# A change to a kernel

A Trainium2 kernel in Tile. Each change is traced through the code before it is run; then its result is given, and at the end why.

## The inputs

The reference program's inputs, by name, type and shape:

~~~text
L0_attn_x: float32 [1, 4096, 256]
L0_attn_Wq: float32 [256, 256]
L0_attn_bq: float32 [256]
L0_attn_Wk: float32 [256, 256]
L0_attn_bk: float32 [256]
L0_attn_Wv: float32 [256, 256]
L0_attn_bv: float32 [256]
L0_attn_Wo: float32 [256, 256]
L0_attn_bo: float32 [256]
L0_attn_dp_w1: float32 [256, 128]
L0_attn_dp_b1: float32 [128]
L0_attn_ln_g: float32 [128]
L0_attn_ln_b: float32 [128]
L0_attn_dp_w2: float32 [128, 1]
L0_attn_dp_b2: float32 [1]
L0_attn_g_w1: float32 [1, 16]
L0_attn_g_b1: float32 [16]
L0_attn_g_w2: float32 [16, 1]
L0_attn_g_b2: float32 [1]
L0_ffn_w_shared_in: float32 [256, 512]
L0_ffn_w_shared_out: float32 [256, 256]
L0_ffn_w1_shared: float32 [256, 512]
L0_ffn_w2: float32 [8, 256, 256]
L0_ffn_w_gate: float32 [256, 8]
L0_ffn_gate_bias: float32 [8]
L0_c: float32 [1, 256]
L0_wmod: float32 [256, 1536]
L1_attn_Wq: float32 [256, 256]
L1_attn_Wk: float32 [256, 256]
L1_attn_Wv: float32 [256, 256]
L1_attn_Wb: float32 [256, 4]
L1_attn_Wgamma: float32 [256, 4]
L1_attn_rot_logit: float32 [4]
L1_attn_conv_q: float32 [256, 4]
L1_attn_conv_k: float32 [256, 4]
L1_attn_conv_v: float32 [256, 4]
L1_attn_o_norm_w: float32 [64]
L1_attn_Wo: float32 [256, 256]
L1_attn_frac_conv_w: float32 [4, 256, 2]
L1_attn_frac_gate_w: float32 [256, 1]
L1_attn_frac_gate_b: float32 [1]
L1_attn_mixer_norm_w: float32 [256]
L1_ffn_weight_q: int8 [256, 256]
L1_ffn_weight_scale: float32 [256]
L1_ffn_bias: float32 [256]
L1_c: float32 [1, 256]
L1_wmod: float32 [256, 1536]
~~~

## The kernel

This version passes the check below. Parts that the changes do not touch are left out, as marked.

~~~python
from contextlib import ExitStack
import concourse.bass as bass
import concourse.tile as tile
from concourse import mybir
from concourse._compat import with_exitstack
F32 = mybir.dt.float32
F32R = mybir.dt.float32r
BF16 = mybir.dt.bfloat16
I8 = mybir.dt.int8
I32 = mybir.dt.int32
AF = mybir.ActivationFunctionType
ALU = mybir.AluOpType
AX = mybir.AxisListType
PSUM = bass.MemoryType.PSUM
P = 128
S = 4096
C = 256
NT = S // P
NB = S // 512
# ... lines 20 to 22 left out
AHEAD = 4
HIGH = -4096
# ... lines 25 to 29 left out
C_QK = 0
C_KQ = C_QK + P
C_N = C_KQ + P
# ... lines 33 to 45 stand in the diff
    a, b = i[:, None], i[None, :]
    chunk = (a // 32) == (b // 32)
    k = np.zeros((P, K_N), np.float32)
    k[:, K_ID : K_ID + P] = np.eye(P)
# ... lines 50 to 59 left out
    ang = np.arange(S, dtype=f)[:, None] * freq[None, :]
# ... lines 61 to 83 left out
class _Net:
    def __init__(self, ctx, tc, a, out):
        self.ctx, self.tc, self.nc, self.a, self.out = ctx, tc, tc.nc, a, out
        self.n = 0
    def t(self, pool, shape, tag, dt=F32, bufs=None):
        self.n += 1
        more = {} if bufs is None else {"bufs": bufs}
        return pool.tile(shape, dt, tag=tag, name=f"{tag}_{self.n}", **more)
# ... lines 92 to 95 left out
    def cols(self, pool, vec, n, tag):
# ... lines 97 to 107 left out
    def mm(self, out, lhsT, rhs, start=True, skip=False):
        self.tc.keep_in_program_order(
            self.nc.tensor.matmul(out, lhsT, rhs, start=start, stop=True, skip_group_check=skip)
        )
# ... lines 112 to 116 left out
        self.ident = self.k[:, K_ID : K_ID + P]
# ... lines 118 to 121 left out
    def modulations(self, wp, pp):
# ... lines 123 to 134 left out
        eye = self.ident.unsqueeze(1)
        self.mods = [{}, {}]
        def load(layer, two):
            cols = slice(512 * two, 512 * two + 512)
            src = self.a[f"L{layer}_wmod"].rearrange("(k p) n -> p k n", p=P)
            nc.sync.dma_start(out=wms[layer][:, :, cols], in_=src[:, :, cols])
        def made(layer, two):
# ... lines 142 to 145 left out
            for n, name in enumerate((("sa", "ca"), ("ga", "sb"), ("cb", "gb"))[two]):
                row = ps[:, C * n : C * n + C]
# ... lines 148 to 150 left out
                col = self.t(cp, [P, 2], f"{name}{layer}")
                own = self.o[:, 26, :].rearrange("p (k q) -> p k q", k=2)
# ... lines 153 to 161 left out
                if layer == 1 and name in ("sb", "cb"):
                    wide = self.t(cp, [P, C], f"{name}r")
# ... lines 164 to 176 left out
    def attention(self):
# ... lines 178 to 183 left out
        dp = self.ctx.enter_context(tc.tile_pool(name="halves", bufs=1, space=bass.MemoryType.DRAM))
# ... lines 185 to 187 left out
        for at in (C_QK, C_KQ):
# ... lines 189 to 196 left out
        with ExitStack() as c:
# ... lines 198 to 205 left out
            self.early = e(tc.tile_pool(name="early", bufs=2))
# ... lines 207 to 228 left out
        steps, need, first, order, ahead = self.steps, self.need, self.first, self.order, self.ahead
# ... lines 230 to 240 left out
        values, tail = None, None
        later, count = [], 0
# ... lines 243 to 271 left out
        cols = slice(0, S) if b is None else slice(512 * b, 512 * (b + 1))
# ... lines 273 to 280 left out
        cols = slice(512 * T, 512 * (T + 1))
# ... lines 282 to 289 left out
    def attn_inputs(self):
        nc, tc, a = self.nc, self.tc, self.a
        gate = self.t(self.ctx_attn, [P, NT], "gate")
        with tc.tile_pool(name="aw", bufs=1) as wp, tc.tile_pool(name="ain", bufs=2) as ip, tc.tile_pool(
# ... lines 294 to 365 left out
                def by_channel(k):
                    ps = self.t(pp, [P, 512], "ps")
                    for s in range(4):
                        self.tp(ps[:, s * P : (s + 1) * P], x4[:, s, k * P : (k + 1) * P], self.ident)
                    nc.scalar.activation(
                        hT[:, k, :], ps, AF.Identity, bias=m["sa"][:, k : k + 1], scale=m["ca"][:, k : k + 1]
                    )
# ... lines 373 to 393 left out
                def gates():
                    pg = self.t(pp, [P, 4], "ps")
                    for s in range(4):
                        self.mm(pg[:, s : s + 1], more["g16"][:, s * P : (s + 1) * P], gw2)
                    self.dv(nc.vector.tensor_copy(glog[:, 4 * b : 4 * b + 4], pg))
# ... lines 399 to 473 left out
    def values(self, n):
        return self.vall[:, n, 0 : 16 * 17].rearrange("p (h d) -> p h d", d=17)[:, :, 0:16]
    def maxima(self, g, T, k):
# ... lines 477 to 479 left out
        pieces = []
        def add(pair, tiles, reduced, masked=False):
# ... lines 482 to 531 left out
        def halves():
            nm = self.t(self.rowp, [P, 4, 4], "nm")
            self.dv(nc.vector.tensor_reduce(nm, mx[:, :, :, 0 : 2 + T], AX.X, ALU.max, negate=True))
            hi = pad[:, :, 0, :]
# ... lines 536 to 553 left out
    def weighted(self, g, T):
# ... lines 555 to 561 left out
        def times_values(n, es, half):
            parts, at = [], 0
# ... lines 564 to 566 left out
            if len(parts) == 1:
                j, lo, w, at = parts[0]
                parts = [(j, lo, w // 2, at), (j, lo + w // 2, w // 2, at + w // 2)]
            some = parts[: len(parts) // 2] if half == 0 else parts[len(parts) // 2 :]
            for i, (j, lo, w, at) in enumerate(some):
                for h in range(4):
                    head = 17 * (4 * g + h)
                    self.mm(
# ... lines 575 to 578 left out
                        skip=True,
# ... lines 580 to 585 left out
        def logits(n, es, pair):
# ... lines 587 to 592 left out
            for j, lo, w in units[n]:
                for par, ps in enumerate(pss):
                    rows = slice(64 * par, 64 * par + 50)
                    self.mm(
# ... lines 597 to 600 left out
                        skip=masked,
# ... lines 602 to 607 left out
        for n in range(len(units)):
            es = []
            yield (
                [lambda n=n, es=es, pair=pair: logits(n, es, pair) for pair in range(2)],
                lambda half, n=n, es=es: times_values(n, es, half),
# ... lines 613 to 615 left out
        ps = self.t(self.ps_m, [P, 2, 512], "m")
# ... lines 617 to 631 left out
    def mixture(self):
        nc, tc = self.nc, self.tc
        with ExitStack() as c:
            e = c.enter_context
            self.mw = e(tc.tile_pool(name="mw", bufs=1))
            self.ms = e(tc.tile_pool(name="ms", bufs=2))
            self.xp = e(tc.tile_pool(name="mx", bufs=3))
            self.pa = e(tc.tile_pool(name="mpa", bufs=4, space=PSUM))
            self.pb = e(tc.tile_pool(name="mpb", bufs=4, space=PSUM))
            self.xd = self.t(self.dram, [NB, P, 4, C], "xd")
            self.xs = {0: self.t(self.xp, [P, 4, C], "x")}
            self.load_x(1)
            self.w["2"] = [self.t(self.mw, [P, 2, 8, C], f"w2{k}", F32R) for k in range(2)]
            so = self.t(self.mw, [P, 2, C], "wso")
            nc.sync.dma_start(out=so, in_=self.w["so"])
            self.w["so"] = so
            for n, f in enumerate(self.before_experts(0)):
                f()
# ... lines 650 to 656 stand in the diff
                ahead = self.before_experts(b + 1) if b + 1 < NB else []
                slots = [0, 0, 1, 2, 3, 5, 7, 7, 9, 10, 10, 11, 12, 13, 14, 15, 16, 17]
                for n, f in enumerate(self.experts(b)):
# ... lines 660 to 744 stand in the diff
        self.dv(nc.vector.tensor_scalar(cut.bitcast(I32), full.bitcast(I32), HIGH, None, ALU.bitwise_and))
        nc.scalar.copy(high, cut)
        self.dv(nc.gpsimd.tensor_tensor(low, full, cut, ALU.subtract))
    def mixture_vectors(self):
        nc, a, cp = self.nc, self.a, self.const
        m = self.mods[0]
# ... lines 751 to 757 left out
        def kept(to, src, shape, op, by):
            t = self.t(self.early, [P, 512], "full")
            flat = t[:, 0 : shape[0] * shape[1]]
            wide = flat.rearrange("p (k n) -> p k n", k=shape[0])
            nc.sync.dma_start(out=wide, in_=src)
            nc.gpsimd.tensor_tensor(wide, wide, by.unsqueeze(1).to_broadcast([P, *shape]), op)
            nc.sync.dma_start(out=to, in_=wide)
# ... lines 765 to 767 left out
        xs = a["L0_attn_x"].rearrange("o (n p) c -> p (o n) c", p=P)
        for n in (0, 2):
            kept(x0[:, n : n + 2, :], xs[:, n : n + 2, :], (2, C), ALU.add, bo)
    def mixture_early(self):
# ... lines 772 to 776 left out
        pieces = []
# ... lines 778 to 782 left out
    def split(self, src, high, low):
        nc = self.nc
        full = self.t(self.early, [P, 512], "full")
        nc.sync.dma_start(out=full, in_=src)
        cut = self.t(self.early, [P, 512], "cut")
# ... lines 788 to 790 left out
    def split_expert(self, pool, k, e):
        nc, w = self.nc, self.w
        src = self.a["L0_ffn_w2"][e : e + 2, k * P : (k + 1) * P, :].rearrange("e p c -> p e c")
        full = self.t(pool, [P, 512], "full")
        nc.sync.dma_start(out=full.rearrange("p (e c) -> p e c", e=2), in_=src)
        gb2 = self.mods[0]["gb"].unsqueeze(1).to_broadcast([P, 2, C])
        wide = full.rearrange("p (e c) -> p e c", e=2)
        nc.vector.tensor_tensor(wide, wide, gb2, ALU.mult)
        cut = self.t(pool, [P, 512], "cut")
# ... lines 800 to 803 left out
    def before_experts(self, b):
        nc, sp, w, m = self.nc, self.ms, self.w, self.mods[0]
        x4 = self.xs[b]
        oT = self.t(sp, [P, 2, 512], "oT", bufs=1)
        hT = self.t(sp, [P, 2, 512], "hT", bufs=1)
# ... lines 809 to 818 left out
        xn = self.t(sp, [P, 4, C], "xn", bufs=1)
# ... lines 820 to 829 left out
        def projected(half):
# ... lines 831 to 835 left out
            two = slice(2 * half, 2 * half + 2)
# ... lines 837 to 852 left out
        def by_channel(k):
            ps = self.t(self.pa, [P, 512], "a")
            for s in range(4):
                self.tp(ps[:, s * P : (s + 1) * P], xn[:, s, k * P : (k + 1) * P], self.ident)
            nc.scalar.activation(
                hT[:, k, :], ps, AF.Identity, bias=m["sb"][:, k : k + 1], scale=m["cb"][:, k : k + 1]
            )
            self.halves(hT[:, k], hs[:, 0, k], hs[:, 1, k])
        def wide(t):
            return t.unsqueeze(2).to_broadcast([P, 4, 8])
        def gate():
            pg = self.t(self.pa, [P, 4, 8], "a")
# ... lines 865 to 904 left out
        def hidden(i, hc, second):
            sums[second] = ps = self.t(self.pa, [P, 512], "a")
            cols = slice(second * C + hc * P, second * C + (hc + 1) * P)
            products = [(k, wi, hi) for k in range(2) for wi, hi in ((0, 0), (0, 1), (1, 0))]
# ... lines 909 to 919 left out
        pieces = [
# ... lines 921 to 936 left out
    def experts(self, b):
# ... lines 938 to 940 left out
        pieces = []
# ... lines 942 to 946 left out
        def pair(x, rows, s, ep):
            ps = self.t(self.pb, [P, 2, C], "b")
            products = [(k, hi, wi) for k in range(2) for hi, wi in ((0, 0), (0, 1), (1, 0))]
# ... lines 950 to 962 left out
        for s in range(4):
            x, rows = self.xs[b][:, s, :], slice(s * P, (s + 1) * P)
            pieces.append(lambda x=x, rows=rows: shared(x, rows))
            for ep in range(4):
                pieces.append(lambda x=x, rows=rows, s=s, ep=ep: pair(x, rows, s, ep))
        return pieces
    def layer1(self):
        nc, tc, a = self.nc, self.tc, self.a
        with ExitStack() as c:
            e = c.enter_context
            self.wp = wp = e(tc.tile_pool(name="lw", bufs=1))
            self.sp = e(tc.tile_pool(name="ls", bufs=2))
            self.kept = e(tc.tile_pool(name="lk", bufs=KEPT))
            self.xp = e(tc.tile_pool(name="lx", bufs=4))
            self.dp = e(tc.tile_pool(name="ld", bufs=2, space=bass.MemoryType.DRAM))
# ... lines 978 to 987 stand in the diff
                nc.gpsimd.memset(u, 0.0)
# ... lines 989 to 999 stand in the diff
            ahead = 0.0
            for at in back:
                if at is not None:
                    alone(at)
                ahead += RATE
                while ahead >= 1.0:
                    next(front, None)
                    ahead -= 1.0
    def stream(self, parts):
        waiting = []
        def later(n, f, quiet=False):
            waiting.append([n, f, quiet])
        def due(step):
            for w in waiting:
                w[0] -= step
            while any(w[0] <= 0 for w in waiting):
                w = next(w for w in waiting if w[0] <= 0)
# ... lines 1017 to 1020 left out
        for at in parts(later):
            yield at
            yield from due(1)
        while waiting:
            yield from due(1)
    def layer1_weights(self):
        nc, a, wp = self.nc, self.a, self.wp
        m = self.mods[1]
# ... lines 1029 to 1031 left out
        w["bg"] = self.t(wp, [P, 2, 9], "bg")
        for src, lo, hi in (("Wb", 0, 4), ("Wgamma", 4, 8), ("frac_gate_w", 8, 9)):
            nc.sync.dma_start(
                out=w["bg"][:, :, lo:hi], in_=a["L1_attn_" + src].rearrange("(k p) n -> p k n", p=P)
            )
        w["bgb"] = self.t(wp, [P, 9], "bgb")
        nc.vector.memset(w["bgb"], 0.0)
# ... lines 1039 to 1054 stand in the diff
        w["unmix"] = self.t(wp, [P, 4], "unmix")
        nc.vector.tensor_scalar(w["unmix"], w["mix"], -1.0, 1.0, ALU.mult, ALU.add)
        w["o"] = self.weight(wp, a["L1_attn_Wo"], C, "Wo")
        onw = self.t(wp, [P, 1], "onw")
        for half in range(2):
            nc.sync.dma_start(
                out=onw[64 * half : 64 * half + 64, :],
# ... lines 1062 to 1068 left out
        words = self.t(self.sp, [P, 2, C // 4], "gs", I32)
# ... lines 1070 to 1073 left out
        for k in range(2):
            ps = self.t(self.pf, [P, C], "f", BF16)
# ... lines 1076 to 1079 left out
            nc.vector.tensor_copy(w["qT"][:, k, :], ps)
        w["wsg"] = self.rows(wp, a["L1_ffn_weight_scale"], C, "wsg")
        nc.vector.tensor_tensor(w["wsg"], w["wsg"], m["gb"], ALU.mult)
# ... lines 1083 to 1104 stand in the diff
    def norm_block(self, b):
        nc, sp = self.nc, self.sp
        x4 = self.xs[b]
        st = self.t(sp, [P, 4, 6], "nst")
        mv = self.t(sp, [P, 4, 2], "nmv")
        rs = self.t(sp, [P, 4], "nrs")
        nm = self.t(sp, [P, 4], "nnm")
        def statistics(ss):
            for s in ss:
                self.dv(nc.vector.bn_stats(st[:, s, :], x4[:, s, :]))
            for s in ss:
                self.dv(nc.vector.bn_aggr(mv[:, s, :], st[:, s, :]))
        def roots():
            ve = self.t(sp, [P, 4], "nve")
            self.dv(nc.vector.tensor_scalar(ve, mv[:, :, 1], LN_EPS, None, ALU.add))
            nc.gpsimd.tensor_tensor(rs, ve, self.mhalf[:, 0:4], ALU.pow)
        def apply():
            self.dv(nc.vector.scalar_tensor_tensor(nm, mv[:, :, 0], -1.0, rs, ALU.mult, ALU.mult))
            self.xn = xn = self.t(sp, [P, 4, C], "nxn", bufs=1)
            for s in range(4):
                nc.scalar.activation(
                    xn[:, s, :], x4[:, s, :], AF.Identity, bias=nm[:, s : s + 1], scale=rs[:, s : s + 1]
                )
        return [lambda: statistics((0, 1)), lambda: statistics((2, 3)), roots, apply]
    def tp(self, out, src, ident):
        self.tc.keep_in_program_order(self.nc.tensor.transpose(out, src, ident))
    def dv(self, ins):
        self.tc.keep_in_program_order(ins)
    def mma(self, out, lhsT, rhs, k, n):
# ... lines 1134 to 1158 stand in the diff
        )
# ... lines 1160 to 1166 stand in the diff
        yield None
        gc = self.t(sp, [P, 4, 4, 4], "gc", bufs=1)
        for s in range(4):
            nc.gpsimd.tensor_tensor(
                gc[:, s],
                bg[:, s, 4:8].unsqueeze(2).to_broadcast([P, 4, 4]),
                w["masks"][:, D_CH : D_CH + 4].unsqueeze(1).to_broadcast([P, 4, 4]),
                ALU.mult,
            )
        self.blocks[b] = blk = {"bg": bg, "trig": trig}
# ... lines 1177 to 1213 stand in the diff
            turn = blk["trig"][:, s, 32 * z : 32 * z + 32].unsqueeze(1).to_broadcast([P, 4, 32])
            nc.gpsimd.tensor_tensor(cs[:, z], turn, mix, ALU.mult)
        rot = self.t(sp, [P, 2, 4, 64], "rot")
        for h in range(4):
            nc.scalar.activation(rot[:, :, h, :], qk[:, :, h, :], AF.Identity, scale=w["unmix"][:, h : h + 1])
        by = [self.t(sp, [P, 8, 32, 2], f"by{z}", bufs=1) for z in range(2)]
        rot8 = rot.rearrange("p i h d -> p (i h) d")
        kept["rot"] = rot
        def turning():
            for z in range(2):
                self.dv(
                    nc.vector.tensor_tensor(
                        by[z].rearrange("p (i h) f two -> p i (h f) two", i=2),
                        qk.rearrange("p i h (f two) -> p i (h f) two", two=2),
                        cs[:, z]
                        .rearrange("p h f -> p (h f)")
                        .unsqueeze(1)
# ... lines 1231 to 1235 left out
        def turned():
            t = self.t(sp, [P, 8, 64], "turned", bufs=1)
            self.dv(
                nc.vector.tensor_tensor(t[:, :, 0:32], by[0][:, :, :, 0], by[1][:, :, :, 1], ALU.subtract)
            )
            self.dv(nc.vector.tensor_tensor(t[:, :, 32:64], by[1][:, :, :, 0], by[0][:, :, :, 1], ALU.add))
            self.dv(nc.vector.tensor_tensor(rot8, rot8, t, ALU.add))
            kept["sq"] = t
            nc.scalar.activation(t, rot8, AF.Square)
        def lengths():
            ss = self.t(sp, [P, 8], "ss")
            self.dv(nc.vector.tensor_reduce(ss, kept.pop("sq"), AX.X, ALU.add))
# ... lines 1248 to 1252 left out
            for h in range(4):
                nc.scalar.activation(kk[:, h, :], rot[:, 1, h, :], AF.Identity, scale=rk[:, h : h + 1])
        later(1, turning, quiet=True)
# ... lines 1256 to 1289 stand in the diff
        def mixed():
            self.dv(nc.vector.scalar_tensor_tensor(mixer, mixer, rg, w["gmw"], ALU.mult, ALU.mult))
            x = self.xs[b][:, s, :]
# ... lines 1293 to 1299 stand in the diff
        ps = self.t(self.pf, [P, 2, 2, P], "f")
        for src, out in ((kept["rot"][:, 0], ps[:, 0]), (kept["kk"], ps[:, 1])):
            for pair in range(2):
                self.tp(
                    out[:, pair, :],
                    src[:, 2 * pair : 2 * pair + 2, :].rearrange("p h d -> p (h d)"),
                    self.ident,
                )
        nc.scalar.copy(qT, ps[:, 0])
        nc.scalar.copy(kT, ps[:, 1])
        kept.update(qT=qT, kT=kT)
    def products(self, n, later):
        nc, sp, kept = self.nc, self.sp, self.tiles[n]
        b, t = divmod(n, 4)
        if t == 0:
            self.Ls = self.t(sp, [P, 32, 32], "Ls")
        beta = self.blocks[b]["bg"][:, t, 0:4]
        ps = [self.t(self.pf, [P, 2, P], "f") for _ in range(2)]
        for pair in range(2):
            for par in range(2):
                rows = slice(64 * par, 64 * par + 64)
                self.mm(ps[par][:, pair, :], kept["kT"][rows, pair, :], kept["kT"][rows, pair, :])
        L = self.t(sp, [P, 4, P], "L", bufs=1)
        for h in range(4):
            pair, par = divmod(h, 2)
            nc.scalar.activation(L[:, h, :], ps[par][:, pair, :], AF.Identity, scale=beta[:, h : h + 1])
        flat = self.t(self.dp, [32 * 513], "dL")
        dL = flat[0 : 32 * 512].rearrange("(i c h j) -> i c h j", c=4, h=4, j=32)
        diagonal = flat.rearrange("(i z) -> i z", z=513)[:, 0:512].rearrange("i (c h z) -> i c h z", c=4, h=4)
        for c in range(4):
            at = slice(32 * c, 32 * c + 32)
            nc.sync.dma_start(out=dL[:, c], in_=L[at, :, at])
        for c in range(4):
            nc.sync.dma_start(out=diagonal[:, c, :, 0:1], in_=beta[32 * c : 32 * c + 32, :].unsqueeze(2))
        for e in range(2):
            at = 64 * e + 16 * t
            nc.sync.dma_start(out=self.Ls[at : at + 16], in_=dL.rearrange("i c h j -> (c h) i j"))
        if t == 3:
            self.solve(b, later)
    def solve(self, b, later):
        nc, sp, Ls = self.nc, self.sp, self.Ls
        T = self.t(sp, [P, 16, 32], "T", bufs=1)
        nc.gpsimd.memset(T, 0.0)
        for e in range(2):
            half = slice(64 * e, 64 * e + 64)
# ... lines 1345 to 1348 left out
        def column(j):
# ... lines 1350 to 1360 left out
            self.dv(nc.vector.tensor_tensor(below, below, step[:, 0:m, 0:n], ALU.subtract))
        def last():
            column(30)
            dU = self.t(self.dp, [4, 4, 4, 32, 32], "dU")
# ... lines 1365 to 1369 left out
            for t in range(4):
                for c in range(4):
                    at = slice(32 * c, 32 * c + 32)
                    nc.sync.dma_start(
                        out=self.U[(4 * b + t) % 6][at, :, at], in_=dU[t, c].rearrange("h j r -> j h r")
                    )
# ... lines 1376 to 1382 stand in the diff
        self.columns = self.columns[n:]
    def backs(self, later):
        for n in range(NT):
            if n == 0:
                self.from_inverse(0)
                yield 0
            yield from self.scan(n, later)
            for at, f, quiet in (
# ... lines 1391 to 1405 left out
        nc, kept = self.nc, self.tiles[n]
        U = self.U[n % 6]
        ps = self.t(self.pf, [P, 4, P], "f")
# ... lines 1409 to 1418 left out
    def scan(self, n, later):
        nc, sp, kept = self.nc, self.sp, self.tiles[n]
        u, wT, gm = kept["u"], kept["w"], self.blocks[n // 4]["gm"][:, n % 4]
        kept["states"] = []
        kept["ut"] = ut = self.t(sp, [P, 4, 64], "ut")
        for c in range(4):
            rows = slice(32 * c, 32 * c + 32)
            state = self.state
            kept["states"].append(state)
            pw = self.t(self.pw, [P, 2, 512], "w")
            for pair in range(2):
                for par in range(2):
                    half = slice(64 * par, 64 * par + 64)
                    self.mm(pw[rows, par, 64 * pair : 64 * pair + 64], wT[half, pair, rows], state[half, pair, :])
            gs = self.t(sp, [P, 2, 64], "gs")
            for pair in range(2):
# ... lines 1435 to 1441 stand in the diff
                    u[rows].rearrange("p (a b) d -> p a b d", b=2),
                    pw[rows, :, 0:128].rearrange("p b (a d) -> p a b d", d=64),
                    ALU.subtract,
# ... lines 1445 to 1447 left out
            yield b if (c == 2 and n + 1 < NT) else None
            if c == 2 and n + 1 < NT:
                self.from_inverse(n + 1)
                yield None
            for pair in range(2):
                for par in range(2):
                    h = 2 * pair + par
                    self.mm(
                        pw[64 * par : 64 * par + 64, 0, 128 + 64 * pair : 192 + 64 * pair],
                        kept["kk"][rows, h, :],
# ... lines 1458 to 1464 stand in the diff
                )
            )
            yield None
    def weights(self, n):
        nc, kept = self.nc, self.tiles[n]
        ps = [self.t(self.pf, [P, 2, P], "f") for _ in range(2)]
        for pair in range(2):
            for par in range(2):
                rows = slice(64 * par, 64 * par + 64)
                self.mm(ps[par][:, pair, :], kept["kT"][rows, pair, :], kept["qT"][rows, pair, :])
        self.solving()
        kept["A"] = A = self.t(self.sp, [P, 4, P], "A")
        mask = self.w["masks"][:, D_INC : D_INC + P].unsqueeze(1).to_broadcast([P, 2, P])
        for par, ps in enumerate(ps):
# ... lines 1479 to 1481 left out
    def outputs(self, n):
        nc, sp, kept = self.nc, self.sp, self.tiles[n]
        po = self.t(self.pw, [P, 2, 512], "o")
        for c in range(4):
            rows = slice(32 * c, 32 * c + 32)
            for pair in range(2):
                for par in range(2):
                    half = slice(64 * par, 64 * par + 64)
# ... lines 1490 to 1499 left out
        for h in range(4):
            pair, par = divmod(h, 2)
            self.mm(
# ... lines 1503 to 1506 left out
                skip=True,
# ... lines 1508 to 1512 left out
        nc, sp, kept = self.nc, self.sp, self.tiles[n]
# ... lines 1514 to 1522 left out
        self.dv(nc.vector.scalar_tensor_tensor(os_, os_, 1.0 / 64, kept["eps"], ALU.mult, ALU.add))
        kept["ro"] = self.power(sp, os_, 4, "ro")
    def normed_outputs(self, n):
        nc, kept = self.nc, self.tiles[n]
# ... lines 1527 to 1536 left out
        nc, kept = self.nc, self.tiles[n]
        ps = self.t(self.pf, [P, 2, P], "f")
# ... lines 1539 to 1544 left out
        kept = self.tiles[n]
# ... lines 1546 to 1549 left out
        nc, sp, kept = self.nc, self.sp, self.tiles[n]
# ... lines 1551 to 1560 left out
        nc, sp, kept, m = self.nc, self.sp, self.tiles[n], self.mods[1]
# ... lines 1562 to 1568 left out
        self.dv(nc.vector.tensor_reduce(am, y, AX.X, ALU.max, apply_absolute_value=True))
# ... lines 1570 to 1572 left out
        nc, sp, kept = self.nc, self.sp, self.tiles[n]
# ... lines 1574 to 1581 left out
        nc, kept = self.nc, self.tiles[n]
        ps = self.t(self.pf, [P, 2, P], "f", BF16)
# ... lines 1584 to 1588 left out
        kept = self.tiles[n]
# ... lines 1590 to 1593 left out
        nc, kept = self.nc, self.tiles.pop(n)
# ... lines 1595 to 1602 left out
def two_layers(ctx: ExitStack, tc: tile.TileContext, a: dict, out: bass.AP):
    net = _Net(ctx, tc, a, out)
    net.setup()
    net.dram = ctx.enter_context(tc.tile_pool(name="kept", bufs=1, space=bass.MemoryType.DRAM))
    net.right = ExitStack()
    net.o = net.t(net.right.enter_context(tc.tile_pool(name="heads", bufs=1, side="right")), [P, NT, C], "o")
    net.keys = net.right.enter_context(tc.tile_pool(name="keys", bufs=1, side="right"))
    with tc.tile_pool(name="attn", bufs=1) as ap_:
# ... lines 1611 to 1614 left out
_OUTS = [((1, S, C), "float32")]
# ... lines 1616 to 1630 left out
    shape, dtype = _OUTS[0]
# ... lines 1632 to 1636 left out
~~~

## The check

Each version is built for the chip and then run in the instruction-level simulator with its race detector on. The run must end, and the outputs must be finite and agree with the reference within bounds. A version can fail by a data race, a semaphore race, a deadlock, NaN or inf, wrong values, a read of memory that it has not written, or a refusal by the build. The simulator fills memory that was never written with NaN and refuses most reads of bytes that still belong to an earlier tile. Tile gives a tile its slot at its first write; tiles of one tag take their slots in the order in which the code first writes them, while other ready work may be reordered; a deadlock over slots is found when the kernel is built. The race detector takes semaphore waits and drains, with what follows from them, as order. Queue order serves between TensorE's matmuls and transposes, except in the row-tile case below; on another engine it does not order a compute instruction's write after an earlier compute instruction's read, whatever the distance. It also counts as data races, when nothing orders them, two engines on one PSUM bank and 32-partition quadrant, reads included; two matmuls from different row tiles of one tiling mode into one bank and quadrant; and two Pool instructions in which different Q7 cores both read or both write the same 16 partitions, the cores being counted from each operand's start partition. A wait on an engine's compute instruction covers its earlier compute instructions. Most reads of SBUF or PSUM bytes last written under another tensor's name are refused, padding included.

## Change 1, to the kernel above

~~~diff
--- before.py
+++ after.py
@@ -33,13 +33,10 @@
 D_INC = 0
 D_CH = D_INC + P
 D_N = D_CH + 4
-LEAD = 21
-RATE = 48 / 60
-KEPT = 9
-A_N = 4 * 2 * 2 * 512
-B_W = {3: 384, 2: 384, 1: 384, 0: 256}
-B_AT = {3: A_N, 2: A_N + 4 * 384, 1: A_N + 8 * 384, 0: A_N + 12 * 384}
-W_N = A_N + 12 * 384 + 4 * 256
+LEAD = 10
+RATE = 35 / 60
+KEPT = 10
+KINDS = ("q", "k", "v", "m")
 def _constants():
     import numpy as np
     i = np.arange(P)
@@ -650,7 +647,8 @@
                 if 9 <= n < 13:
                     for k in range(2):
                         self.split_expert(self.ms, k, 2 * (n - 9))
-            taps = self.taps_in_weights()
+            self.taps_by_row()
+            pieces = []
             for b in range(NB):
                 if b + 2 < NB:
                     self.load_x(b + 2)
@@ -660,85 +658,82 @@
                     f()
                     while ahead and slots[-len(ahead)] <= n:
                         ahead.pop(0)()
-                    if b and n in (1, 4, 8) and taps:
-                        taps.pop(0)()
+                    if n % 2 and pieces:
+                        pieces.pop(0)()
                 nc.sync.dma_start(out=self.xd[b], in_=self.xs.pop(b))
                 if b == NB - 2:
                     self.right.close()
-                    self.taps = self.t(
-                        self.ctx.enter_context(tc.tile_pool(name="taps", bufs=1, side="right")),
-                        [P, W_N],
-                        "taps",
-                        F32R,
-                    )
-                    for at in range(0, W_N, 1728):
-                        nc.sync.dma_start(
-                            out=self.taps[:, at : at + 1728].bitcast(F32), in_=self.td[:, at : at + 1728]
-                        )
+                    pieces = self.front_weights()
     def load_x(self, b):
         self.xs[b] = x4 = self.t(self.xp, [P, 4, C], "x")
         xs = self.a["L0_attn_x"].rearrange("o (n p) c -> p (o n) c", p=P)
         self.nc.sync.dma_start(out=x4, in_=xs[:, 4 * b : 4 * b + 4, :])
-    def taps_in_weights(self):
-        nc, a, dp = self.nc, self.a, self.dram
-        self.td = td = self.t(dp, [P, W_N], "td")
-        taps = self.t(self.mw, [P, 3 * C, 4], "taps")
-        wide = self.t(self.mw, [P, 2, 3 * C], "wqkv")
-        for i, name in enumerate("qkv"):
-            cols = slice(C * i, C * i + C)
+    def taps_by_row(self):
+        nc, a = self.nc, self.a
+        self.rows_of = {}
+        for name in "qkv":
+            self.rows_of[name] = t = self.t(self.mw, [P, C, 4], "taps" + name)
             nc.sync.dma_start(
-                out=taps[:, cols, :].rearrange("p c t -> p (c t)"),
+                out=t.rearrange("p c t -> p (c t)"),
                 in_=a["L1_attn_conv_" + name].rearrange("c t -> (c t)").partition_broadcast(P),
             )
+        self.rows_of["m"] = t = self.t(self.mw, [P, C, 2], "tapsm")
+        for i in range(4):
             nc.sync.dma_start(
-                out=wide[:, :, cols], in_=a["L1_attn_W" + name].rearrange("(k p) n -> p k n", p=P)
-            )
-        fw = self.t(self.mw, [P, 4, 2, 2], "fw")
+                out=t[32 * i : 32 * i + 32].rearrange("p c t -> p (c t)"),
+                in_=a["L1_attn_frac_conv_w"][i].rearrange("c t -> (c t)").partition_broadcast(32),
+            )
+        self.fw = fw = self.t(self.mw, [P, 4, 2, 2], "fw")
         nc.sync.dma_start(
             out=fw.rearrange("p i k t -> p (i k) t"),
             in_=a["L1_attn_frac_conv_w"].rearrange("i (k p) t -> p (i k) t", p=P),
         )
-        own = self.t(self.mw, [P, 2], "own")
-        self.dv(nc.vector.tensor_tensor(own, fw[:, 0, :, 1], fw[:, 1, :, 1], ALU.add))
-        for i in (2, 3):
-            self.dv(nc.vector.tensor_tensor(own, own, fw[:, i, :, 1], ALU.add))
-        self.dv(nc.vector.tensor_scalar(own, own, 2.0, None, ALU.add))
-        pieces = []
-        def kept(full, outs):
-            _, n, width = full.shape
-            cut = self.t(self.ms, [P, 512], "cut")[:, 0 : n * width].rearrange("p (n w) -> p n w", n=n)
+    def front_weights(self):
+        nc, tc, a = self.nc, self.tc, self.a
+        fp = self.fp = self.ctx.enter_context(tc.tile_pool(name="front", bufs=1, side="right"))
+        self.fx = self.ctx.enter_context(tc.tile_pool(name="shifts", bufs=3, side="right"))
+        self.wqkv = wqkv = self.t(fp, [P, 2, 2, 3 * C], "wqkv", F32R)
+        self.cw = cw = {kind: self.t(fp, [P, 8, 32], "cw" + kind) for kind in KINDS}
+        self.own = own = self.t(fp, [P, 2, P], "own")
+        self.rows_d = {}
+        zero = self.t(fp, [P, 2, 8], "zero")
+        nc.gpsimd.memset(zero, 0.0)
+        for kind in KINDS:
+            ahead = 8 if kind == "m" else 3
+            self.rows_d[kind] = d = self.t(self.dram, [C, ahead + S], "d" + kind)
+            nc.sync.dma_start(
+                out=d[:, 0:ahead].rearrange("(k p) n -> p k n", p=P), in_=zero[:, :, 0:ahead]
+            )
+        def projection(i, name):
+            full = self.t(self.ms, [P, 512], "full")
+            wide = full.rearrange("p (k n) -> p k n", k=2)
+            nc.sync.dma_start(out=wide, in_=a["L1_attn_W" + name].rearrange("(k p) n -> p k n", p=P))
+            cut = self.t(self.ms, [P, 512], "cut")
             self.dv(nc.vector.tensor_scalar(cut.bitcast(I32), full.bitcast(I32), HIGH, None, ALU.bitwise_and))
-            self.dv(nc.gpsimd.tensor_tensor(full, full, cut, ALU.subtract))
-            for half, of in enumerate((cut, full)):
-                for i in range(n):
-                    nc.sync.dma_start(out=td[:, outs[half][i] : outs[half][i] + width], in_=of[:, i, :])
-        def queries_keys(t, k):
-            full = self.t(self.ms, [P, 512], "full").unsqueeze(1)
-            self.dv(
-                nc.vector.tensor_tensor(full[:, 0], wide[:, k, 0:512], taps[:, 0:512, t], ALU.mult)
-            )
-            kept(full, [[512 * (4 * t + 2 * half + k)] for half in range(2)])
-        def values(t):
-            full = self.t(self.ms, [P, 512], "full").rearrange("p (k n) -> p k n", k=2)
-            by = taps[:, 512:768, t].unsqueeze(1).to_broadcast([P, 2, C])
-            self.dv(nc.vector.tensor_tensor(full, wide[:, :, 512:768], by, ALU.mult))
-            outs = [
-                [B_AT[t] + B_W[t] * (2 * half + k) + (P if k == 0 and t else 0) for k in range(2)]
-                for half in range(2)
-            ]
-            kept(full, outs)
-        def mixer(t):
-            full = self.t(self.ms, [P, 512], "full")[:, 0:C].rearrange("p (k n) -> p k n", k=2)
+            cols = slice(C * i, C * i + C)
+            two = cut.rearrange("p (k n) -> p k n", k=2)
+            nc.scalar.copy(wqkv[:, 0, :, cols], two)
+            self.dv(nc.gpsimd.tensor_tensor(wqkv[:, 1, :, cols], wide, two, ALU.subtract))
+        def taps(kind):
+            for t in range(4):
+                at = slice(32 * t, 32 * t + 32)
+                row = self.rows_of[kind][at, :, 0 if kind == "m" else t].rearrange("p (g c) -> p g c", c=32)
+                eye = self.ident[at, at].unsqueeze(1).to_broadcast([32, 8, 32])
+                self.dv(nc.vector.tensor_tensor(cw[kind][at], row, eye, ALU.mult))
+        def unshifted():
+            col = self.t(self.ms, [P, 2], "own")
+            fw = self.fw
+            self.dv(nc.vector.tensor_tensor(col, fw[:, 0, :, 1], fw[:, 1, :, 1], ALU.add))
+            for i in (2, 3):
+                self.dv(nc.vector.tensor_tensor(col, col, fw[:, i, :, 1], ALU.add))
+            self.dv(nc.vector.tensor_scalar(col, col, 2.0, None, ALU.add))
             for k in range(2):
-                col = own[:, k : k + 1] if t == 3 else fw[:, 2 - t, k, 0:1]
-                self.dv(nc.vector.tensor_scalar(full[:, k], self.ident, col, None, ALU.mult))
-            kept(full, [[B_AT[t] + B_W[t] * (2 * half + k) + C * k for k in range(2)] for half in range(2)])
-        for t in range(4):
-            pieces += [lambda t=t, k=k: queries_keys(t, k) for k in range(2)]
-            pieces.append(lambda t=t: values(t))
-            if t:
-                pieces.append(lambda t=t: mixer(t))
-        return pieces
+                self.dv(nc.vector.tensor_scalar(own[:, k, :], self.ident, col[:, k : k + 1], None, ALU.mult))
+        return (
+            [lambda i=i, name=name: projection(i, name) for i, name in enumerate("qkv")]
+            + [lambda kind=kind: taps(kind) for kind in KINDS]
+            + [unshifted]
+        )
     def halves(self, full, high, low):
         nc = self.nc
         cut = self.t(self.ms, [P, 512], "cut")
@@ -978,10 +973,8 @@
             self.pf = e(tc.tile_pool(name="lf", bufs=4, space=PSUM))
             self.pw = e(tc.tile_pool(name="lpw", bufs=1, space=PSUM))
             self.layer1_weights()
-            self.hT = self.t(wp, [P, 2, 8 + 512], "hT")
-            self.hh = self.t(wp, [P, 2, 2, 8 + 512], "hh", F32R)
-            nc.gpsimd.memset(self.hT[:, :, 0:8], 0.0)
-            nc.gpsimd.memset(self.hh[:, :, :, 0:8].bitcast(F32), 0.0)
+            self.hT = self.t(wp, [P, 2, 512], "hT")
+            self.hh = self.t(wp, [P, 2, 2, 512], "hh", F32R)
             self.load_block(0)
             self.U = [self.t(wp, [P, 4, P], f"U{i}") for i in range(6)]
             for u in self.U:
@@ -989,11 +982,13 @@
             self.state = self.t(self.sp, [P, 2, 64], "S", bufs=7)
             nc.vector.memset(self.state, 0.0)
             self.tiles, self.blocks, self.solved, self.columns = {}, {}, 0, []
+            self.shifts, self.conv = {}, {}
+            self.loaded = self.convolved = self.projected_to = 0
             front, back = self.stream(self.fronts), self.stream(self.backs)
             def alone(b):
                 while self.solved < b + 1:
                     next(front, None)
-                    self.solving()
+                    self.solving(3)
             alone(0)
             for _ in range(LEAD):
                 next(front, None)
@@ -1039,16 +1034,6 @@
         nc.sync.dma_start(out=w["bgb"][:, 8:9], in_=a["L1_attn_frac_gate_b"].partition_broadcast(P))
         w["ones"] = self.t(wp, [P, P], "ones")
         nc.gpsimd.memset(w["ones"], 1.0)
-        fw = self.t(wp, [P, 2, 2], "fw")
-        for i in range(2):
-            nc.sync.dma_start(
-                out=fw[:, i, :],
-                in_=a["L1_attn_frac_conv_w"][2 + i, :, 0].rearrange("(k p) -> p k", p=P),
-            )
-        w["far"] = self.t(wp, [P, 2, 2, P], "far")
-        for i in range(2):
-            for k in range(2):
-                nc.vector.tensor_scalar(w["far"][:, i, k, :], self.ident, fw[:, i, k : k + 1], None, ALU.mult)
         rl = self.rows(wp, a["L1_attn_rot_logit"], 4, "rl")
         w["mix"] = self.t(wp, [P, 4], "mix")
         nc.scalar.activation(w["mix"], rl, AF.Sigmoid)
@@ -1083,22 +1068,36 @@
         w["bgo"] = self.rows(wp, a["L1_ffn_bias"], C, "bgo")
         nc.vector.tensor_tensor(w["bgo"], w["bgo"], m["gb"], ALU.mult)
     def fronts(self, later):
-        nc = self.nc
         for f in self.norm_block(0):
             f()
+        for k in range(2):
+            yield from self.by_channels(0, k)
+        yield from self.gates(0, later)
+        yield from self.project(0)
         for b in range(NB):
-            yield from self.project(b, later)
+            more = b + 1 < NB
             for s in range(4):
-                if s == 2 and b + 1 < NB:
+                n = 4 * b + s
+                parts = self.mix(b, s, later)
+                for kinds in ("qk", "vm"):
+                    if s in (0, 2):
+                        for kind in kinds:
+                            self.convolve(b, s // 2, kind)
+                            yield None
+                    next(parts)
+                    yield None
+                later(3, lambda n=n: self.keys_by_channel(n))
+                later(4, lambda n=n: self.products(n, later))
+                if s == 1 and more:
                     self.load_block(b + 1)
-                    for k, f in enumerate(self.norm_block(b + 1)):
-                        later(4 + 2 * k, f, quiet=True)
-                yield from self.convolve(b, s, later)
-                n = 4 * b + s
-                later(4, lambda n=n: self.by_channel(n))
-                later(6, lambda n=n: self.products(n, later))
-            nc.gpsimd.tensor_copy(self.hT[:, :, 0:8], self.hT[:, :, 512:520])
-            nc.gpsimd.tensor_copy(self.hh[:, :, :, 0:8], self.hh[:, :, :, 512:520])
+                    for at, f in zip((1, 2, 3, 5), self.norm_block(b + 1)):
+                        later(at, f, quiet=True)
+                if s == 2 and more:
+                    for k in range(2):
+                        yield from self.by_channels(b + 1, k)
+            if more:
+                yield from self.gates(b + 1, later)
+                yield from self.project(b + 1)
     def load_block(self, b):
         self.xs[b] = x4 = self.t(self.xp, [P, 4, C], "x")
         self.nc.sync.dma_start(out=x4, in_=self.xd[b])
@@ -1134,25 +1133,35 @@
         self.tc.keep_in_program_order(
             self.nc.tensor.matmul(out, lhsT, rhs, start=(k == 0), stop=(k == n - 1))
         )
-    def project(self, b, later):
-        nc, w, m, sp = self.nc, self.w, self.mods[1], self.sp
+    def load_shifts(self):
+        while self.loaded < min(self.convolved + 3, self.projected_to):
+            self.load_shift(*divmod(self.loaded // 4, 2), KINDS[self.loaded % 4])
+            self.loaded += 1
+    def load_shift(self, b, h, kind):
+        xs = self.t(self.fx, [P, 8, 256], "shifts")
+        self.shifts[kind] = xs
+        rows = self.rows_d[kind].rearrange("(g c) n -> c g n", c=32)
+        for i in range(4):
+            at = 512 * b + 256 * h + (8 - 2**i if kind == "m" else i)
+            self.nc.sync.dma_start(out=xs[32 * i : 32 * i + 32], in_=rows[:, :, at : at + 256])
+    def by_channels(self, b, k):
+        nc, m, sp = self.nc, self.mods[1], self.sp
         xn, hT, hh = self.xn, self.hT, self.hh
-        for k in range(2):
-            ps = self.t(self.pf, [P, 512], "f")
-            for s in range(4):
-                self.tp(ps[:, s * P : (s + 1) * P], xn[:, s, k * P : (k + 1) * P], self.ident)
-            nc.scalar.activation(
-                hT[:, k, 8:520], ps, AF.Identity, bias=m["sa"][:, k : k + 1], scale=m["ca"][:, k : k + 1]
-            )
-            cut = self.t(sp, [P, 512], "cut", bufs=1)
-            self.dv(
-                nc.vector.tensor_scalar(
-                    cut.bitcast(I32), hT[:, k, 8:520].bitcast(I32), HIGH, None, ALU.bitwise_and
-                )
-            )
-            nc.scalar.copy(hh[:, 0, k, 8:520], cut)
-            nc.gpsimd.tensor_tensor(hh[:, 1, k, 8:520], hT[:, k, 8:520], cut, ALU.subtract)
-            yield None
+        ps = self.t(self.pf, [P, 512], "f")
+        for s in range(4):
+            self.tp(ps[:, s * P : (s + 1) * P], xn[:, s, k * P : (k + 1) * P], self.ident)
+        nc.scalar.activation(
+            hT[:, k], ps, AF.Identity, bias=m["sa"][:, k : k + 1], scale=m["ca"][:, k : k + 1]
+        )
+        at = 8 + 512 * b
+        nc.sync.dma_start(out=self.rows_d["m"][k * P : (k + 1) * P, at : at + 512], in_=hT[:, k])
+        cut = self.t(sp, [P, 512], "pT")
+        self.dv(nc.vector.tensor_scalar(cut.bitcast(I32), hT[:, k].bitcast(I32), HIGH, None, ALU.bitwise_and))
+        nc.scalar.copy(hh[:, 0, k], cut)
+        nc.gpsimd.tensor_tensor(hh[:, 1, k], hT[:, k], cut, ALU.subtract)
+        yield None
+    def gates(self, b, later):
+        nc, w, sp, hT = self.nc, self.w, self.sp, self.hT
         trig = self.t(sp, [P, 4, 64], "trig")
         nc.sync.dma_start(
             out=trig, in_=self.a["const_trig"].rearrange("(n p) f -> p n f", p=P)[:, 4 * b : 4 * b + 4, :]
@@ -1160,7 +1169,7 @@
         pg = self.t(self.pf, [P, 4, 9], "f")
         for s in range(4):
             for k in range(2):
-                self.mma(pg[:, s, :], hT[:, k, 8 + s * P : 8 + (s + 1) * P], w["bg"][:, k, :], k, 2)
+                self.mma(pg[:, s, :], hT[:, k, s * P : (s + 1) * P], w["bg"][:, k, :], k, 2)
         bg = self.t(sp, [P, 4, 9], "bgs")
         self.dv(nc.vector.tensor_tensor(bg, pg, w["bgb"].unsqueeze(1).to_broadcast([P, 4, 9]), ALU.add))
         nc.scalar.activation(bg, bg, AF.Sigmoid)
@@ -1177,37 +1186,58 @@
         def gammas():
             pgm = self.t(self.pf, [P, 4, 2, 2, 4], "f")
             self.mm(pgm.rearrange("p s a b c -> p (s a b c)"), w["ones"], gc.rearrange("p s h c -> p (s h c)"))
-            blk["gm"] = gm = self.t(sp, [P, 4, 2, 4], "gm", bufs=3)
+            blk["gm"] = gm = self.t(sp, [P, 4, 2, 4], "gm", bufs=4)
             for par in range(2):
                 half = slice(64 * par, 64 * par + 64)
                 nc.scalar.copy(gm[half], pgm[half, :, :, par, :])
         later(4, gammas)
-    def convolve(self, b, s, later):
+    def project(self, b):
+        nc = self.nc
+        halves = ((0, 0), (0, 1), (1, 0))
+        for i, kind in enumerate("qkv"):
+            for ch in range(2):
+                ps = self.t(self.pf, [P, 512], "f")
+                cols = slice(C * i + P * ch, C * i + P * ch + P)
+                for n, (k, (wi, hi)) in enumerate((k, z) for k in range(2) for z in halves):
+                    self.mma(ps, self.wqkv[:, wi, k, cols], self.hh[:, hi, k], n, 6)
+                pT = self.t(self.sp, [P, 512], "pT")
+                nc.scalar.copy(pT, ps)
+                at = 3 + 512 * b
+                nc.sync.dma_start(out=self.rows_d[kind][P * ch : P * ch + P, at : at + 512], in_=pT)
+                if ch:
+                    self.projected_to = 8 * b + (8 if kind == "v" else i + 1)
+                    self.load_shifts()
+                yield None
+    def convolve(self, b, h, kind):
+        nc = self.nc
+        xs, cw = self.shifts[kind], self.cw[kind]
+        ps = self.t(self.pf, [P, 2, 256], "f")
+        for k in range(2):
+            if kind == "m":
+                self.mm(ps[:, k], self.own[:, k], self.hT[:, k, 256 * h : 256 * h + 256], skip=True)
+            for g in range(4):
+                n = 4 * k + g
+                self.mm(ps[32 * g : 32 * g + 32, k], cw[:, n], xs[:, n], start=kind != "m", skip=True)
+        self.conv[kind] = out = self.t(self.fp, [P, 2, 256], "conv" + kind)
+        if kind == "m":
+            nc.scalar.copy(out, ps)
+        else:
+            nc.scalar.activation(out, ps, AF.Silu)
+        self.convolved += 1
+        self.load_shifts()
+    def mix(self, b, s, later):
         nc, w, sp = self.nc, self.w, self.sp
         blk = self.blocks[b]
         bg = blk["bg"][:, s, :]
         kept = {}
         self.tiles[4 * b + s] = kept
-        halves = ((0, 0), (0, 1), (1, 0))
-        def shifted(half, k, t):
-            at = 8 + s * P - (3 - t)
-            return self.hh[:, half, k, at : at + P]
+        at = slice(P * (s % 2), P * (s % 2) + P)
         pqk = self.t(self.pf, [P, 2, C], "f")
-        for t in range(4):
+        for i, kind in enumerate("qk"):
             for k in range(2):
-                for wi, hi in halves:
-                    at = 512 * (4 * t + 2 * wi + k)
-                    self.mm(
-                        pqk.rearrange("p i c -> p (i c)"),
-                        shifted(hi, k, t),
-                        self.taps[:, at : at + 512],
-                        start=(t == 0 and k == 0 and (wi, hi) == (0, 0)),
-                        skip=True,
-                    )
-            if t < 3:
-                yield None
+                self.tp(pqk[:, i, P * k : P * k + P], self.conv[kind][:, k, at], self.ident)
         qk = self.t(sp, [P, 2, 4, 64], "qk", bufs=1)
-        nc.scalar.activation(qk.rearrange("p i h d -> p (i h d)"), pqk.rearrange("p i c -> p (i c)"), AF.Silu)
+        nc.scalar.copy(qk.rearrange("p i h d -> p (i h d)"), pqk.rearrange("p i c -> p (i c)"))
         cs = self.t(sp, [P, 2, 4, 32], "cs", bufs=1)
         mix = w["mix"].unsqueeze(2).to_broadcast([P, 4, 32])
         for z in range(2):
@@ -1256,34 +1286,16 @@
         later(2, turned, quiet=True)
         later(4, lengths, quiet=True)
         yield None
-        pvf = self.t(self.pf, [P, 4, P], "f")
-        flat = pvf.rearrange("p a c -> p (a c)")
-        for t in (3, 2, 1, 0):
+        pvm = self.t(self.pf, [P, 2, C], "f")
+        for i, kind in enumerate("vm"):
             for k in range(2):
-                lo = P if k or not t else 0
-                for wi, hi in halves:
-                    at = B_AT[t] + B_W[t] * (2 * wi + k)
-                    self.mm(
-                        flat[:, lo : lo + B_W[t]],
-                        shifted(hi, k, t),
-                        self.taps[:, at : at + B_W[t]],
-                        start=(t == 3 and k == 0 and (wi, hi) == (0, 0)),
-                        skip=True,
-                    )
-            yield None
-        for i in range(2):
-            for k in range(2):
-                at = 8 + s * P - 4 * (i + 1)
-                self.mm(
-                    pvf[:, 3 * k, :], self.hT[:, k, at : at + P], w["far"][:, i, k, :], start=False, skip=True
-                )
+                self.tp(pvm[:, i, P * k : P * k + P], self.conv[kind][:, k, at], self.ident)
         kept["v"] = v = self.t(self.kept, [P, 4, 64], "v")
-        nc.scalar.activation(v.rearrange("p h d -> p (h d)"), flat[:, P : 3 * P], AF.Silu)
+        nc.scalar.copy(v.rearrange("p h d -> p (h d)"), pvm[:, 0])
         mixer = self.t(sp, [P, C], "mixer", bufs=1)
         ssq = self.t(sp, [P, 1], "ssq")
-        two = mixer.rearrange("p (k c) -> p k c", k=2)
-        nc.scalar.activation(two, pvf[:, 0:4:3, :], AF.Square, accum_out=ssq)
-        nc.scalar.copy(two, pvf[:, 0:4:3, :])
+        nc.scalar.activation(mixer, pvm[:, 1], AF.Square, accum_out=ssq)
+        nc.scalar.copy(mixer, pvm[:, 1])
         nc.gpsimd.tensor_scalar(ssq, ssq, 1.0 / C, LN_EPS, ALU.mult, ALU.add)
         rg = self.power(sp, ssq, 1, "rg")
         nc.gpsimd.tensor_tensor(rg, rg, bg[:, 8:9], ALU.mult)
@@ -1293,7 +1305,7 @@
             nc.gpsimd.tensor_tensor(x, mixer, x, ALU.add)
         later(3, mixed, quiet=True)
         yield None
-    def by_channel(self, n):
+    def keys_by_channel(self, n):
         nc, kept = self.nc, self.tiles[n]
         qT = self.t(self.kept, [P, 2, P], "qT")
         kT = self.t(self.kept, [P, 2, P], "kT")
@@ -1376,7 +1388,7 @@
             self.solved += 1
         def begin():
             self.columns = [lambda j=j: column(j) for j in range(30)] + [last]
-        later(8, begin, quiet=True)
+        later(4, begin, quiet=True)
     def solving(self, n=2):
         for f in self.columns[:n]:
             f()
@@ -1435,7 +1447,7 @@
                 nc.scalar.activation(
                     gs[:, pair, :], state[:, pair, :], AF.Identity, scale=gm[:, pair, c : c + 1]
                 )
-            self.solving(3)
+            self.solving(4)
             self.dv(
                 nc.vector.tensor_tensor(
                     ut[rows].rearrange("p (a b) d -> p a b d", b=2),
@@ -1458,7 +1470,7 @@
                         ut[rows, h, :],
                     )
             self.state = self.t(sp, [P, 2, 64], "S", bufs=7)
-            self.solving()
+            self.solving(3)
             self.dv(
                 nc.vector.tensor_tensor(
                     self.state, gs, pw[:, 0, 128:256].rearrange("p (a d) -> p a d", d=64), ALU.add
~~~

### Trace

1. The hunks, in order.
- Constants: LEAD 21→10, RATE 48/60→35/60, KEPT 9→10. The `W_N` layout goes.
- Mixture: `taps_by_row` fills `tapsq/k/v/m` and `fw`. `front_weights` opens the right-side pools `front` and `shifts` (3 slots), fills `wqkv`, `cw*` and `own`, and zeroes the heads of DRAM `dq..dm`.
- `layer1`: `hT` and `hh` lose their 8-column history. `far` goes.
- `fronts` is reordered. `load_shift(s)`, `by_channels`, `gates`, `project`, `convolve` and `mix` replace the old project/convolve. `gm` gets 4 slots, and `cut` shares tag `pT` (2).
- `begin` is due at 4 instead of 8. `solving` runs 3, 4 and 3 columns.

2. Space. The old `taps` held 13824·4 = 55296 bytes. The new right side holds wqkv 12288, cw 4096, own 1024, zero 64, conv 4·2048 = 8192 and shifts 3·8192 = 24576, which makes 50240. `far` also frees 2 KiB, against a tenth kept slot and a second `pT`. The total cannot be formed, but the change is small.

3. Are the eight pieces all issued? `pieces` has 3+4+1 = 8 entries and is set at the end of b = 6. `experts(7)` has 4·5 = 20 entries, so n odd gives ten pops. `rows_of` and `fw` lie in `mw`, still open. All `cw`, `own` and `wqkv` bytes are written.

4. Tap arithmetic. `cw[kind][at]` takes rows 32t..32t+31 times `ident[at, at]`; both inputs start in one quadrant. `xs[32*i..]` holds channel 32g+c at column 512b+256h+i. Data starts at column 3, so row block i is token x−3+i, which is tap i. For "m", 8−2**i gives shifts 1, 2, 4, 8, the old shifts for mixer rows 0, 1, 2, 3. The farthest read for b=0, h=0 starts at 0, inside the zeroed head. At h=1 the qkv reads end at 512b+515 = 3+512(b+1), exactly written by `project(b)`. The "m" reads end at 512b+519, within 520.

5. PSUM in `convolve`. `ps` is [P,2,256] fp32, 2048 bytes, one bank. For "q", each `start=True` clears bits in bank × quadrant g. At k=1 this clears the bits of the k=0 columns, but those sums are complete and the Trainium skill's PSUM page says only bits are cleared. For "m", the full `own` matmul with start sets columns of half k in all four quadrants, then four M=32 matmuls accumulate. The next `own` clears bits only after half 0 is finished. K is 128 each time, so the row tile is always the same; no row-tile conflict.

6. Shift slots. `load_shifts` stops at `convolved + 3`. After project q, `projected_to` is 1 and q(0,0) is loaded; after k, 2; after v, 8, so v is loaded and m waits for the first convolve. Then convolve order q,k,v,m matches `KINDS`. Three outstanding loads have three different kinds, so the dictionary entry is not replaced early. At the last trip `loaded` reaches 64 and stops.

7. Is `hT` overwritten early? `by_channels(b+1)` runs at s == 2 after `convolve(b,1,"m")`, the last reader. `hh` is read only by `project(b)`. `xn`: norm pieces are due at 1,2,3,5 from s == 1, and s == 2 has six ticks first, so `apply` has set it.

8. Does `mix` match two `next` calls? The printed generator yields once after registering `lengths` and once at its end. conv q,k are read in the first part, v,m in the second; h=1 overwrites them only at s = 2. `lengths` is due at 4. For s odd, `keys_by_channel` is registered two ticks after the mix and runs three later, at 5, so `kk` exists.

9. Single-slot `mixer`. Ticks from the block's start: q 1, k 2, first part, 3, v 4, m 5, second part, 6. `mixed(s0)` is registered after tick 5 and due at 8. For s = 1 the second part comes after tick 7, so `mixer(s1)` is first written in the code before `mixed(s0)` reads. A cycle over the slot? The blocked instruction is a ScalarE Square, which is not wrapped in `dv`. Its followers are a ScalarE copy, gpsimd operations and `power`, whose body is left out. `mixed(s0)` needs only the old mixer, rg(s0), x and the earlier kept VectorE work. No printed VectorE instruction between the two depends on mixer(s1), so `mixed(s0)` can go first and free the slot. s=2's second part follows tick 13, after `mixed(s1)` at 10. No cycle follows from printed lines.

10. Pace. Front steps per block: 16+2+1+6 = 25 ticks, plus eight tile pieces and gammas if each non-quiet piece yields once, 34. The old code gives 48 by the same count, its own constant, so the reading fits. RATE is 35, so the front gains one step a block.

11. `U` has six entries and `last(b)` writes tiles 4b..4b+3. Is it issued before `from_inverse(4b-3)`? `alone(0)` spends 11 calls after begin(0), LEAD 10 more. begin(1) is 14 calls into the back loop, near iteration 24, and last(1) comes about a tile later, after `from_inverse(1)`. For b=7, 14+6·34 = 218 calls, less about 11 because the final block has no projection ticks: 207, iteration 355. One back tile is about 15 iterations, fewer counted early as the stages fill, so 355 lies near the start of tile 24. The printed calls give 4+3+4+3+4 = 18 columns before `from_inverse(25)`, two more with `weights`, below the 31 needed. The order holds, though narrowly; lines 1391 to 1405 are left out.

12. load_block(4) comes near iteration 95, while tile 3's scan ends near 53; about 42 iterations remain for its tail. At load_block(7) it is 269 against 233. The old code had about 34 by the same count. From begin(1) on, `begin` replaces `columns` only after about 58 iterations, or about 39 for the last block, in which over 70 columns can be spent; none is dropped.

13. DRAM order. The shift reads overlap earlier writes of the same `d` tensors, and Tile's tracked accesses put completion waits there, which is what the Trainium skill's DMA page requires for a read after a write. Head zeros are written under the same name.

14. Weighing. No certain fault was found. The riskiest new accesses are `mixer(s1)` ahead of `mixed(s0)`, closed by the unwrapped `nc.scalar.activation(mixer, ...)`, and the reuse of `U` at b=7, closed by the 31-column count. The forecast is a pass, with a slot deadlock or stale inverse as the remaining risk.

Verdict before the run: it passes the check (chance of passing: 66 in 100).

### Result

The version passed the check. It also gave the right result on a Trainium2 chip.

## Why change 1 passed

A near version deadlocked:

~~~text
DeadlockException: Deadlock detected!
Tile eps_8989_33651 (needed by I-33652, InstTensorScalarPtr from kernel.py::1276) is waiting for a slot of tag 'eps' of pool 'lk' (bufs=8); all of that tag's slots are held by eps_8372_31188, eps_8516_31748, eps_8567_31952, eps_8646_32284, eps_8697_32477, eps_8838_33047, eps_8891_33259, eps_8972_33578.
Tile kk_8990_33653 (needed by I-33654, InstActivation from kernel.py::1279) is waiting for a slot of tag 'kk' of pool 'lk' (bufs=8); all of that tag's slots are held by kk_8373_31190, kk_8517_31750, kk_8568_31954, kk_8647_32286, kk_8698_32479, kk_8839_33049, kk_8892_33261, kk_8973_33580.
[cut]
~~~

From that version to this one (the hunks that bear on the fault; 6 others are left out):

~~~diff
--- before.py
+++ after.py
@@ -34,8 +34,8 @@
 D_CH = D_INC + P
 D_N = D_CH + 4
-LEAD = 11
+LEAD = 10
 RATE = 35 / 60
-KEPT = 8
-KINDS = ("m", "q", "k", "v")
+KEPT = 10
+KINDS = ("q", "k", "v", "m")
 def _constants():
     import numpy as np
@@ -1384,5 +1389,5 @@
         def begin():
             self.columns = [lambda j=j: column(j) for j in range(30)] + [last]
-        later(5, begin, quiet=True)
+        later(4, begin, quiet=True)
     def solving(self, n=2):
         for f in self.columns[:n]:
@@ -1443,5 +1448,5 @@
                     gs[:, pair, :], state[:, pair, :], AF.Identity, scale=gm[:, pair, c : c + 1]
                 )
-            self.solving(3)
+            self.solving(4)
             self.dv(
                 nc.vector.tensor_tensor(
@@ -1466,5 +1471,5 @@
                     )
             self.state = self.t(sp, [P, 2, 64], "S", bufs=7)
-            self.solving()
+            self.solving(3)
             self.dv(
                 nc.vector.tensor_tensor(
~~~

The tightest place is how many tiles the front keeps open before the back frees them. In the near version, tags `eps` and `kk` of pool 'lk' had `bufs=8`. All eight slots of each were held when the next tile's first writes, I-33652 and I-33654, needed one. Readers that stand in back code include `scan` for `kk` and the `scalar_tensor_tensor` with `kept["eps"]`. Tile hands out slots in code order, so a ninth tile opened before such a reader can finish may close a cycle. That rule comes from the message and Tile's slot behaviour.

The line that differs is `KEPT = 8` against `KEPT = 10`; `LEAD` also drops from 11 to 10. A second likely cause of the depth is `alone(b)`, which draws extra `next(front, None)` calls until block b is solved. This version solves faster: `later(4, begin, ...)`, then `solving(4)` and `solving(3)` per chunk, 7 columns against 5. `alone` should then pull the front ahead less. Which of these edits suffices alone is not run, and the cut message does not show the waiting cycle. The passing kernel before the change had `KEPT = 9`, with `LEAD = 21` and `RATE = 48 / 60`.

The trace in hindsight. The forecast was right, but the place where the near version broke was never tested. Step 1 lists "KEPT 9→10" and step 2 only weighs its space; no step counts open tiles against the 10 slots of `eps` or `kk`. Steps 10 to 12 estimate the pace, which is the right quantity, but apply it to `U`, `x` and `columns`. The 48 and 34 counts, the 50240 bytes and the 18 columns recount correctly. Step 9 rests on the left-out body of `power`, step 11 on left-out lines of `backs`, and step 12 on estimated iterations. The pass settles the doubts over `mixer` and `U` for this build, and the chip's right result agrees.

To carry over. When a change alters a generator's lead, rate or solve pace, count how many tiles are open at once for each tag of the long-lived pool, including the extra steps that a catch-up loop such as `alone` takes, and compare with `bufs`.
